# Pre-norm attention block followed by a routed feed-forward layer

A Trainium2 kernel in Tile, and a series of changes to it. Each change is traced through the code, then its result is given.

The kernel processes eight batches of 512 rows by 256 columns: normalization, 16-head attention, output projection, a second normalization, a top-2 router weight and a GELU feed-forward layer. Large operands are split into a high and a low part, and TensorE multiplies three of the four part products. The main loop walks 128 steps of two query tiles each and runs side work from a table `units` at the positions "a", "e", "b" and "d" of a step; a final loop does the feed-forward layer with the last batch's remaining work woven in. `Ordered` chains the instructions issued through it on each engine in the order the code issues them, so a wait can close a circle only through tile slots. Tags such as `stage` (6 slots), `xn` (1), `xnT` (2) and `hl` (4) are shared by tiles of successive phases.

## The inputs

The reference program's inputs, by name, type and shape:

~~~text
L0_attn_x: float32 [8, 512, 256]
L0_attn_gamma: float32 [256]
L0_attn_w_qkv: float32 [256, 3072]
L0_attn_w_out: float32 [1024, 256]
L0_ffn_router_w: float32 [256, 8]
L0_ffn_w1: float32 [256, 1024]
L0_ffn_b1: float32 [1024]
L0_ffn_w2: float32 [1024, 256]
L0_ffn_b2: float32 [256]
~~~

## The kernel

This version passes the check below.

~~~python
from contextlib import ExitStack
from math import log
import concourse.bass as bass
import concourse.tile as tile
from concourse import mybir
from concourse.bass import ts
from concourse.masks import make_identity
from concourse._compat import with_exitstack
F32 = mybir.dt.float32
F32R = mybir.dt.float32r
F16 = mybir.dt.float16
U32 = mybir.dt.uint32
AF = mybir.ActivationFunctionType
ALU = mybir.AluOpType
AX = mybir.AxisListType
PSUM = bass.MemoryType.PSUM
DRAM = bass.MemoryType.DRAM
HEADS = 16
DH = 64
LN_EPS = 1e-5
NORM_EPS = 1e-12
P = 128
LAG = 4
RING = 2
VW = 130
WARM = 80
EARLY = 6
XB = 3
class Ordered:
    def __init__(self, tc, engine, on=False):
        self.tc, self.engine, self.on, self.last = tc, engine, on, None
    def __getattr__(self, name):
        method = getattr(self.engine, name)
        def issue(*args, **kw):
            i = method(*args, **kw)
            if self.on:
                if self.last is not None:
                    self.tc.add_manual_dep(
                        i.ins, self.last.name,
                        mybir.DependencyInfo(
                            mybir.DependencyClass.NoSync, mybir.DependencyReason.DATA
                        ),
                        reason="order",
                    )
            self.last = i.ins
            return i
        return issue
class Core:
    def __init__(self, tc):
        nc = tc.nc
        self.tensor = Ordered(tc, nc.tensor, True)
        self.vector, self.scalar = Ordered(tc, nc.vector), Ordered(tc, nc.scalar)
        self.gpsimd, self.sync = Ordered(tc, nc.gpsimd), Ordered(tc, nc.sync)
    def keep_order(self, on):
        for e in (self.vector, self.scalar, self.gpsimd, self.sync):
            e.on = on
@with_exitstack
def preln_block(
    ctx: ExitStack,
    tc: tile.TileContext,
    x: bass.AP,
    gamma: bass.AP,
    w_qkv: bass.AP,
    w_out: bass.AP,
    router_w: bass.AP,
    w1: bass.AP,
    b1: bass.AP,
    w2: bass.AP,
    b2: bass.AP,
    out: bass.AP,
):
    nc = Core(tc)
    nc.keep_order(True)
    B, S, D = x.shape
    INNER = HEADS * DH
    NE = router_w.shape[1]
    NF = w1.shape[1] // P
    NT = S // P
    NC = D // P
    NP = HEADS // 2
    NTA = B * NT
    const = ctx.enter_context(tc.tile_pool(name="const", bufs=1))
    stat = ctx.enter_context(tc.tile_pool(name="stat", bufs=1))
    tiny = ctx.enter_context(tc.tile_pool(name="tiny", bufs=3))
    stage = ctx.enter_context(tc.tile_pool(name="stage", bufs=6))
    dram = ctx.enter_context(tc.tile_pool(name="dram", bufs=1, space=DRAM))
    xr = x.rearrange("b (t p) d -> b p t d", p=P)
    outr = out.rearrange("b (t p) d -> b p t d", p=P)
    xs = {}
    def load_x(b, queues=(nc.sync,)):
        xs[b] = const.tile([P, NT, D], F32, tag="x", name=f"x{b}", bufs=XB)
        for i, q in enumerate(queues):
            rows = ts(i, NT // len(queues))
            q.dma_start(out=xs[b][:, rows, :], in_=xr[b][:, rows, :])
    def staged(name, src, eng, shape=(NC, 512)):
        t = stage.tile([P, *shape], F32, tag="stage", name=name)
        eng.dma_start(out=t, in_=src)
        return t
    wqkv_r = w_qkv.rearrange("(c p) f -> p c f", p=P)
    load_x(0, (nc.sync, nc.scalar))
    gam = const.tile([P, NC], F32, name="gam")
    nc.sync.dma_start(out=gam, in_=gamma.rearrange("(c p) -> p c", p=P))
    raw = {}
    for name, off, eng in (
        ("q0", 0, nc.scalar), ("k0", INNER, nc.sync), ("v0", 2 * INNER, nc.sync),
        ("v1", 2 * INNER + 512, nc.sync), ("q1", 512, nc.sync), ("k1", INNER + 512, nc.sync),
    ):
        raw[name] = staged(f"w_{name}", wqkv_r[:, :, off : off + 512], eng)
    for b in range(1, XB):
        load_x(b)
    w_r = const.tile([P, NC, NE], F32, name="w_r")
    b_1 = const.tile([P, NF], F32, name="b_1")
    b_2 = const.tile([P, D], F32, name="b_2")
    def load_small():
        nc.sync.dma_start(out=w_r, in_=router_w.rearrange("(c p) e -> p c e", p=P))
        nc.sync.dma_start(out=b_1, in_=b1.rearrange("(c p) -> p c", p=P))
        nc.sync.dma_start(out=b_2, in_=b2.partition_broadcast(P))
    ident = const.tile([P, P], F32, name="ident")
    make_identity(tc.nc, ident)
    halves = const.tile([P, 2, NT], F32, name="halves")
    nc.vector.memset(halves[:, 0, :], -0.5)
    nc.vector.memset(halves[:, 1, :], 0.5)
    ones = const.tile([P, P], F32R, name="ones")
    nc.vector.memset(ones.bitcast(F32), 1.0)
    gam1 = const.tile([P, NC], F32, name="gam1")
    first = const.tile([P, 1], F32, name="first")
    nc.scalar.activation(first, ones[:, 0:1].bitcast(F32), AF.Exp)
    wqk = [const.tile([P, NC, 2, INNER], F32R, tag=f"big{i}", name=f"wqk{i}") for i in range(2)]
    wr = const.tile([P, NC, 2 * NE], F32R, name="wr")
    def split(hi, lo, src, eng):
        nc.scalar.copy(hi, src)
        return lambda: eng.tensor_tensor(lo, src, hi.bitcast(F32), ALU.subtract)
    def part_qk(n, half, c):
        hi, lo = (w[:, c, "qk".index(n), ts(half, 512)] for w in wqk)
        return hi, lo, raw[f"{n}{half}"][:, c]
    x2d = [dram.tile([P, NT, D], F32, tag=f"x2_{b}", name=f"x2_{b}") for b in range(B)]
    yTd = [dram.tile([P, NC, 2, S], F32, tag=f"yT_{b}", name=f"yT_{b}") for b in range(B)]
    comb = stat.tile([P, B, NT], F32, name="comb")
    with ExitStack() as att:
        work = att.enter_context(tc.tile_pool(name="work", bufs=1))
        e_p = att.enter_context(tc.tile_pool(name="e", bufs=3))
        hl_p = att.enter_context(tc.tile_pool(name="hl", bufs=4))
        o_p = att.enter_context(tc.tile_pool(name="o", bufs=2))
        ps_s = att.enter_context(tc.tile_pool(name="ps_s", bufs=2, space=PSUM))
        ps_o = att.enter_context(tc.tile_pool(name="ps_o", bufs=1, space=PSUM))
        ps_m = att.enter_context(tc.tile_pool(name="ps_m", bufs=3, space=PSUM))
        QK = [
            [work.tile([P, 2, S], F32R, tag=f"{n}{r}", name=f"{n}{r}") for n in ("QT", "KT")]
            for r in range(RING)
        ]
        VT = [work.tile([P, HEADS, VW], F16, tag=f"VT{r}", name=f"VT{r}") for r in range(NT)]
        wv = [work.tile([P, NC, INNER], F32R, tag=f"wv{i}", name=f"wv{i}") for i in range(2)]
        wo = [work.tile([P, NP, D], F32R, tag=f"wo{i}", name=f"wo{i}") for i in range(2)]
        xnT, O, OT, po, hT = {}, {}, {}, {}, {}
        made = {}
        def done(*what):
            made[what] = made.get(what, 0) + 1
        def need(n, *what):
            assert made.get(what, 0) == n, (what, made.get(what))
        def bank(name):
            return ps_m.tile([P, S], F32, tag="pm", name=name)
        scales, wsq = {}, {}
        def square_wv(c, j):
            if j not in wsq:
                wsq[j] = stage.tile([P, NC, 512], F32R, tag="stage", name=f"wsq{j}")
            nc.scalar.activation(
                wsq[j][:, c, :], raw[f"v{j}"][:, c, :], AF.Square, scale=gam1[:, c : c + 1]
            )
        def sum_wv(j):
            pn = bank(f"pn{j}")
            for i in range(4):
                for c in range(NC):
                    nc.tensor.matmul(
                        pn[:, 2 * i : 2 * i + 2], wsq[j][:, c, ts(i, P)], ones[:, 0:2],
                        start=(c == 0 and i == 0), stop=(c == NC - 1), skip_group_check=True,
                    )
            return None, lambda: find_scales(j, pn[:, 0:8].rearrange("p (i two) -> p i two", two=2))
        def find_scales(j, pn):
            v = nc.vector
            n2 = stat.tile([P, 4], F32, name=f"n2_{j}")
            v.tensor_scalar(n2, pn[:, :, 0], 1e-30, 1e36, ALU.max, ALU.min)
            u = stat.tile([P, 4], U32, name=f"u_{j}")
            v.tensor_scalar(u, n2.bitcast(U32), 23, None, ALU.logical_shift_right)
            v.tensor_scalar(u, u, 3, None, ALU.add)
            v.tensor_scalar(u, u, 1, None, ALU.logical_shift_right)
            s = stat.tile([P, 4], U32, name=f"s_{j}")
            v.tensor_scalar(s, u, -1, 202, ALU.mult, ALU.add)
            si = stat.tile([P, 4], U32, name=f"si_{j}")
            v.tensor_scalar(si, u, 52, None, ALU.add)
            v.tensor_scalar(s, s, 23, None, ALU.logical_shift_left)
            v.tensor_scalar(si, si, 23, None, ALU.logical_shift_left)
            scales[j] = s.bitcast(F32), si.bitcast(F32)
        diag = {}
        def place_scales(j):
            diag[j] = stage.tile([P, 4, P], F32R, tag="stage", name=f"dg{j}")
            for i in range(4):
                nc.scalar.activation(
                    diag[j][:, i, :], ident, AF.Copy, scale=scales[j][0][:, i : i + 1]
                )
        def spread_scales(j):
            ps = bank(f"ps{j}")
            for i in range(4):
                nc.tensor.matmul(ps[:, ts(i, P)], ones, diag[j][:, i, :], start=True, stop=True)
            return None, lambda: [scale_wv(c, j, ps) for c in range(NC)]
        def scale_wv(c, j, ps):
            rv = raw[f"v{j}"][:, c, :]
            nc.vector.tensor_tensor(rv, rv, ps, ALU.mult)
            done("scaled", c, j)
        def split_qk1(n, c, eng):
            split(*part_qk(n, 1, c), eng)()
            done("wqk")
        def split_wv(c, j, eng):
            need(1, "scaled", c, j)
            cols = ts(j, 512)
            split(wv[0][:, c, cols], wv[1][:, c, cols], raw[f"v{j}"][:, c, :], eng)()
            done("wv", j)
        raw_o = {}
        def load_wo(j):
            wo_r = w_out.rearrange("(c p) d -> p c d", p=P)
            raw_o[j] = staged(f"w_o{j}", wo_r[:, ts(j, 4), :], nc.sync, (4, D))
        def split_wo(k):
            t, f = raw_o[k // 4][:, k % 4, :], scales[k // 4][1][:, k % 4 : k % 4 + 1]
            hi, lo = wo[0][:, k, :], wo[1][:, k, :]
            nc.scalar.activation(hi, t, AF.Copy, scale=f)
            nc.gpsimd.tensor_scalar(t, t, f, None, ALU.mult)
            nc.gpsimd.tensor_tensor(lo, t, hi.bitcast(F32), ALU.subtract)
            done("wo", k // 4)
        def split_wr():
            split(wr[:, :, 0:NE], wr[:, :, NE : 2 * NE], w_r, nc.vector)()
            done("wr")
        norm1, norm2 = {}, {}
        def new_norm(norm, b, tag):
            norm[b] = [tiny.tile([P, NT], F32, tag=f"{n}{tag}", name=n) for n in ("nm", "ssq")]
        def square(nm, ssq, xt, t):
            sq = e_p.tile([P, D], F32, tag="sq", name="sq", bufs=1)
            c = slice(t, t + 1)
            nc.scalar.activation(sq, xt[:, t, :], AF.Square, bias=nm[:, c], accum_out=ssq[:, c])
        def sums1(b, t):
            if b not in norm1:
                norm1[b] = [tiny.tile([P, NT, 2], F32, tag="mv", name="mv")]
            stats = tiny.tile([P, 6], F32, tag="stats", name="stats")
            nc.vector.bn_stats(stats, xs[b][:, t, :])
            nc.vector.bn_aggr(norm1[b][0][:, t, :], stats)
        def scale1(b):
            var = norm1[b][0][:, :, 1]
            t = tiny.tile([P, 2, NT], F32, tag="pow1", name="pow1")
            nc.vector.tensor_scalar_add(t[:, 0, :], var, LN_EPS)
            nc.vector.tensor_scalar(t[:, 1, :], var, float(D), 1e-30, ALU.mult, ALU.max)
            nc.gpsimd.tensor_tensor(t, t, halves, ALU.pow)
            norm1[b] += [None, t[:, 1, :], t[:, 0, :]]
        def scale1_rest(b):
            norm, rstd = norm1[b][2:]
            nc.vector.tensor_mul(norm, norm, rstd)
            nc.vector.tensor_scalar_max(norm, norm, NORM_EPS)
            nc.vector.reciprocal(norm, norm)
            nc.vector.scalar_tensor_tensor(norm, rstd, float(D) ** 0.5, norm, ALU.mult, ALU.mult)
        xn = {}
        def normalize(norm, b, t, tag):
            if t == 0:
                xn[tag, b] = work.tile([P, NT, D], F32, tag="xn", name=f"{tag}{b}")
            nm, _, sc = norm[b][:3]
            done("xn", tag, b)
            c = slice(t, t + 1)
            mean, op = (nm[:, t, 0:1], ALU.subtract) if tag == "x" else (nm[:, c], ALU.add)
            eng = nc.vector if (tag, b) == ("x", 0) else nc.gpsimd
            eng.tensor_scalar(
                xn[tag, b][:, t, :], xs[b][:, t, :], mean, sc[:, c], op, ALU.mult
            )
        def transpose_x(b, c):
            if c == 0:
                xnT[b] = work.tile([P, NC, 2, S], F32R, tag="xnT", bufs=2, name=f"xnT{b}")
            pt = bank("pt")
            need(NT, "xn", "x", b)
            for t in range(NT):
                nc.tensor.transpose(pt[:, ts(t, P)], xn["x", b][:, t, ts(c, P)], ident)
            g = gam1[:, c : c + 1]
            hi, lo = xnT[b][:, c, 0, :], xnT[b][:, c, 1, :]
            return (
                lambda: nc.scalar.activation(hi, pt, AF.Copy, scale=g),
                lambda: (
                    nc.vector.scalar_tensor_tensor(
                        lo, pt, g, hi.bitcast(F32), ALU.mult, ALU.subtract
                    ),
                    done("xnT", b),
                ),
            )
        PARTS = ((0, 0), (1, 0), (0, 1))
        def make_v(b, t, j):
            pm = bank("pv")
            need(NC, "xnT", b)
            need(NC, "wv", j)
            assert b == 0 or made.get(("pv", b - 1), 0) >= 16 * (j + 1)
            k = 0
            for c in range(NC):
                for i, m in PARTS:
                    nc.tensor.matmul(
                        pm, xnT[b][:, c, i, ts(t, P)], wv[m][:, c, ts(j, 512)],
                        start=(k == 0), stop=(k == 3 * NC - 1),
                    )
                    k += 1
            vt = VT[t][:, 8 * j : 8 * j + 8, :]
            src = pm.rearrange("p (h e) -> p h e", e=DH)
            return (
                lambda: nc.scalar.copy(vt[:, :, 0:DH], src),
                lambda: (
                    nc.vector.tensor_tensor(
                        vt[:, :, DH + 2 : VW], src, vt[:, :, 0:DH], ALU.subtract
                    ),
                    done("v", b, j),
                ),
            )
        def project_qk(pair, n):
            b, p = divmod(pair, NP)
            need(NC, "xnT", b)
            if p >= NP // 2:
                need(2 * NC, "wqk")
            pm = bank("pqk")
            for k in range(3 * NC):
                c, (i, m) = k // 3, PARTS[k % 3]
                nc.tensor.matmul(
                    pm, wqk[m][:, c, n, ts(p, P)], xnT[b][:, c, i, :],
                    start=(k == 0), stop=(k == 3 * NC - 1),
                )
            dst = QK[pair % RING][n]
            hi, lo, scale = dst[:, 0, :], dst[:, 1, :], (DH**-0.5, 1.0)[n]
            return (
                lambda: nc.scalar.activation(hi, pm, AF.Copy, scale=scale),
                lambda: (
                    nc.vector.scalar_tensor_tensor(
                        lo, pm, scale, hi.bitcast(F32), ALU.mult, ALU.subtract
                    ),
                    done("qk", pair),
                ),
            )
        def scores(n):
            pair, t = divmod(n, NT)
            need(2, "qk", pair)
            q, k = QK[pair % RING]
            ps = ps_s.tile([P, 2, S], F32, tag="ps", name="ps")
            for j, (i, m) in enumerate(PARTS):
                for h in range(2):
                    r = ts(h, DH)
                    nc.tensor.matmul(
                        ps[:, h, :], q[r, i, ts(t, P)], k[r, m, :], start=(j == 0), stop=(j == 2)
                    )
            mx = tiny.tile([P, 2], F32, tag="mx", name="mx", bufs=4)
            e = e_p.tile([P, 2, S], F32, tag="e", name="e")
            hl = hl_p.tile([P, 2, 2, S], F16, tag="hl", name="hl")
            hT[n] = hl_p.tile([P, 2, 2, NT, P], F16, tag="hT", name="hT")
            def top():
                nc.vector.tensor_reduce(mx, ps, AX.X, ALU.max, negate=True)
            def exp():
                for h in range(2):
                    nc.scalar.activation(e[:, h, :], ps[:, h, :], AF.Exp, bias=mx[:, h : h + 1])
            def high():
                nc.scalar.copy(hl[:, 0], e)
            def low():
                for h in range(2):
                    nc.gpsimd.tensor_tensor(hl[:, 1, h], e[:, h, :], hl[:, 0, h], ALU.subtract)
                nc.sync.dma_start(
                    out=hT[n].rearrange("p i h c q -> p (i h c) q"),
                    in_=hl.rearrange("p i h s -> p (i h s)"),
                    transpose=True,
                )
            return top, exp, high, low
        def weigh(n):
            pair, t = divmod(n, NT)
            b, p = divmod(pair, NP)
            need(NT, "v", b, p // 4)
            done("pv", b)
            if t % 2 == 0:
                po[n // 2] = ps_o.tile([P, 2, 2, DH + 1], F32, tag="po", name="po")
            dst, a = po[n // 2][:, t % 2], hT.pop(n)
            for h in range(2):
                for c in range(NT):
                    v = VT[c][:, 2 * p + h, :]
                    for i, w, m in ((0, v[:, 0 : DH + 1], DH + 1), (0, v[:, DH + 2 : VW], DH),
                                    (1, v[:, 0 : DH + 1], DH + 1)):
                        nc.tensor.matmul(
                            dst[:, h, 0:m], a[:, i, h, c, :], w,
                            start=(t % 2 == 0 and h == 0 and c == 0 and i == 0 and m == DH + 1),
                            stop=(t % 2 == 1 and h == 1 and c == NT - 1 and i == 1),
                            skip_group_check=True,
                        )
        def divide(k):
            pair, t = k // 2, k % 2 * 2
            rden = tiny.tile([P, 2, 2, 1], F32, tag="rden", name="rden")
            nc.vector.reciprocal(rden, po[k][:, :, :, DH : DH + 1])
            if t == 0:
                O[pair] = o_p.tile([P, NT, 2, DH], F32, tag="O", name=f"O{pair}")
            nc.vector.tensor_tensor(
                O[pair][:, t : t + 2], po.pop(k)[:, :, :, 0:DH],
                rden.to_broadcast([P, 2, 2, DH]), ALU.mult,
            )
            done("O", pair)
        def transpose_o(pair):
            need(2, "O", pair)
            pt = bank("pot")
            o = O.pop(pair).rearrange("p t h d -> p t (h d)")
            for t in range(NT):
                nc.tensor.transpose(pt[:, ts(t, P)], o[:, t, :], ident)
            OT[pair] = stage.tile([P, 2, S], F32R, tag="stage", name=f"OT{pair}")
            hi, lo = OT[pair][:, 0, :], OT[pair][:, 1, :]
            return (
                lambda: nc.scalar.copy(hi, pt),
                lambda: (
                    nc.vector.tensor_tensor(lo, pt, hi.bitcast(F32), ALU.subtract),
                    done("o", pair // 4),
                ),
            )
        def project(b, half, t):
            pm = bank("pp")
            need(NP // 2, "o", 2 * b + half)
            need(NP // 2, "wo", half)
            k = 0
            for p in range(half * NP // 2, (half + 1) * NP // 2):
                o = OT[b * NP + p]
                for i, m in PARTS:
                    nc.tensor.matmul(
                        pm[:, :D], o[:, i, ts(t, P)], wo[m][:, p, :],
                        start=(k == 0), stop=(k == 3 * NP // 2 - 1),
                    )
                    k += 1
            xt = xs[b][:, t, :]
            if half == 0:
                return None, lambda: nc.vector.tensor_tensor(xt, pm[:, :D], xt, ALU.add)
            if t == 0:
                new_norm(norm2, b, 2)
            nm = norm2[b][0][:, t : t + 1]
            def add():
                nc.vector.scalar_tensor_tensor(
                    xt, pm[:, :D], 1.0, xt, ALU.mult, ALU.add, accum_out=nm
                )
                nc.vector.tensor_scalar_mul(nm, nm, -1.0 / D)
                if t == NT - 1:
                    nc.gpsimd.dma_start(out=x2d[b], in_=xs[b])
            return None, add
        def square2(b, t):
            square(*norm2[b][:2], xs[b], t)
        def scale2(b):
            t = tiny.tile([P, NT], F32, tag="pow2", name="pow2")
            nc.vector.tensor_scalar(t, norm2[b][1], 1.0 / D, LN_EPS, ALU.mult, ALU.add)
            nc.gpsimd.tensor_tensor(t, t, halves[:, 0, :], ALU.pow)
            norm2[b].append(t)
        yTs, lgT = {}, {}
        def transpose_y(b, c):
            py = bank("py")
            need(NT, "xn", "y", b)
            for t in range(NT):
                nc.tensor.transpose(py[:, ts(t, P)], xn["y", b][:, t, ts(c, P)], ident)
            yT = stage.tile([P, 2, S], F32R, tag="stage", name=f"yT{b}_{c}")
            yTs[b, c] = yT
            hi, lo = yT[:, 0, :], yT[:, 1, :]
            def high():
                nc.scalar.copy(hi, py)
            def low():
                nc.vector.tensor_tensor(lo, py, hi.bitcast(F32), ALU.subtract)
                done("yT", b)
                nc.gpsimd.dma_start(out=yTd[b][:, c], in_=yT.bitcast(F32))
            return high, low
        def router_logits(b):
            pl = bank("pl")
            need(NC, "yT", b)
            need(1, "wr")
            for c in range(NC):
                yT = yTs.pop((b, c))
                nc.tensor.matmul(
                    pl[0 : 2 * NE, :], wr[:, c, :], yT[:, 0, :],
                    start=(c == 0), stop=False, skip_group_check=True,
                )
                nc.tensor.matmul(
                    pl[0:NE, :], wr[:, c, 0:NE], yT[:, 1, :],
                    start=False, stop=(c == NC - 1), skip_group_check=True,
                )
            lgT[b] = e_p.tile([2 * NE, S], F32, tag="sq", name="lgT", bufs=1)
            return lambda: nc.scalar.copy(lgT[b], pl[0 : 2 * NE, :]), None
        def transpose_logits(b):
            pr = bank("pr")
            for t in range(NT):
                nc.tensor.transpose(
                    pr[:, ts(t, 2 * NE)], lgT[b][:, ts(t, P)], ident[0 : 2 * NE, 0 : 2 * NE]
                )
            lg = tiny.tile([P, NT, 2 * NE], F32, tag="lg", name="lg")
            lgs[b] = lg
            return None, lambda: nc.vector.tensor_copy(lg, pr[:, 0 : NT * 2 * NE])
        lgs = {}
        def route(b):
            prob = tiny.tile([P, NT, NE], F32, tag="prob", name="prob")
            one = tiny.tile([P, NT, 1], F32, tag="one", name="one")
            best = tiny.tile([P, NT, 8], F32, tag="best", name="best")
            tops, v = best[:, :, 0:2], nc.vector
            ones8 = one.to_broadcast([P, NT, NE])
            def best_of(t):
                v.max(best[:, t, :], prob[:, t, :])
            return [
                lambda: v.tensor_tensor(
                    prob, lgs[b][:, :, 0:NE], lgs[b][:, :, NE : 2 * NE], ALU.add
                ),
                lambda: v.tensor_reduce(one, prob, AX.X, ALU.max),
                lambda: v.tensor_tensor(prob, prob, ones8, ALU.subtract),
                lambda: nc.scalar.activation(prob, prob, AF.Exp),
                lambda: v.tensor_reduce(one, prob, AX.X, ALU.add),
                lambda: v.reciprocal(one, one),
                lambda: v.tensor_tensor(prob, prob, ones8, ALU.mult),
                lambda: [best_of(t) for t in range(NT)],
                lambda: v.tensor_reduce(one, tops, AX.X, ALU.add),
                lambda: v.reciprocal(one, one),
                lambda: v.tensor_tensor(tops, tops, one.to_broadcast([P, NT, 2]), ALU.mult),
                lambda: v.tensor_reduce(comb[:, b, :], tops, AX.X, ALU.add),
            ]
        routes = {}
        def route_step(b, k):
            if k == 0:
                routes[b] = route(b)
            routes[b][k]()
        def both(fn, *args):
            for part in fn(*args):
                if part is not None:
                    part()
        cold = e_p.tile([P, 256], F16, tag="sq", name="cold", bufs=1)
        nc.gpsimd.memset(cold, 0.0)
        warm = bank("warm")
        for i in range(WARM):
            nc.tensor.matmul(warm[:, 0:256], cold[:, 0:P], cold, start=True, stop=True)
        for r in range(NT):
            nc.gpsimd.memset(VT[r][:, :, DH : DH + 2], 1.0)
        for t in range(NT):
            sums1(0, t)
        nc.vector.tensor_scalar_add(gam1, gam, 1.0)
        scale1(0)
        lows = [split(*part_qk("q", 0, c), nc.vector) for c in range(NC)]
        for low in lows:
            low()
        scale1_rest(0)
        for t in range(NT):
            normalize(norm1, 0, t, "x")
        lows = [split(*part_qk("k", 0, c), nc.vector) for c in range(NC)]
        for c in range(NC):
            square_wv(c, 0)
        parts = [transpose_x(0, c) for c in range(NC)]
        for high, _ in parts:
            high()
        for _, low in parts:
            low()
        for low in lows:
            low()
        _, scales0 = sum_wv(0)
        parts = [project_qk(0, n) for n in range(2)]
        scales0()
        for high, low in parts:
            high()
            low()
        place_scales(0)
        lows = [spread_scales(0)[1]]
        NS = B * NP * NT
        units = {}
        def at(step, pos, fn, *args):
            units.setdefault((step, pos), []).append((fn, args))
        for c in range(NC):
            at(0, "e", split_wv, c, 0, nc.gpsimd)
            at(1, "d", square_wv, c, 1)
            at(3, "d", split_qk1, "q", c, nc.gpsimd)
            at(3, "d", split_qk1, "k", c, nc.gpsimd)
            at(4, "d", split_wv, c, 1, nc.gpsimd)
        at(2, "b", sum_wv, 1)
        at(3, "d", place_scales, 1)
        at(4, "a", spread_scales, 1)
        at(3, "d", load_small)
        for j in range(2):
            at(5 + j, "d", load_wo, j)
        at(4, "d", split_wr)
        for k in range(NP):
            at(7 + k // 2, "d", split_wo, k)
        for b in range(B):
            s0 = 16 * b
            for p in range(NP):
                at(s0 + 2 * p - 2, "a", project_qk, b * NP + p, 0)
                at(s0 + 2 * p - 2, "a", project_qk, b * NP + p, 1)
                if (b, p) != (B - 1, NP - 1):
                    at(s0 + 2 * p + 4, "b", transpose_o, b * NP + p)
            for t in range(NT):
                at(s0 + (13, 13, 15, 15)[t], "a", project, b, 0, t)
                at(s0 + (3, 3, 9, 9)[t] if b else (5, 5, 7, 9)[t], "a", make_v, b, t, 1)
                at(s0 + (-5, -5, 1, 1)[t] if b else 1, "a", make_v, b, t, 0)
            if b + 1 < B:
                at(s0 + 2, "d", scale1, b + 1)
                at(s0 + 4, "d", scale1_rest, b + 1)
                for t in range(NT):
                    at(s0 + (21, 21, 23, 23)[t], "a", project, b, 1, t)
                    at(s0 + 21 + t, "d", square2, b, t)
                    at(s0 + t // 2, "d", sums1, b + 1, t)
                    at(s0 + 4 + t // 2, "d", normalize, norm1, b + 1, t, "x")
                at(s0 + 25, "d", scale2, b)
                for t in range(NT):
                    at(s0 + 27 + t // 2, "d", normalize, norm2, b, t, "y")
                if b + XB < B:
                    at(s0 + 30, "d", load_x, b + XB)
                for c in range(NC):
                    at(s0 + 31 + 2 * c, "b", transpose_y, b, c)
                    at(s0 + 7 + 2 * c, "b", transpose_x, b + 1, c)
                at(s0 + 35, "b", router_logits, b)
                at(s0 + 37, "b", transpose_logits, b)
                for k in range(12):
                    at(s0 + (39, 40, 42)[(k > 3) + (k > 7)], "d", route_step, b, k)
        del units[-2, "a"]
        def run(step, pos):
            later = []
            for fn, args in units.pop((step, pos), []):
                parts = fn(*args)
                if parts and pos != "d":
                    later.append(parts)
            return later
        def finish(later):
            for parts in later:
                for part in parts:
                    if part is not None:
                        part()
        yT, x2, hs, res, ffn_w, ffn_raw, wide = {}, {}, {}, {}, {}, {}, {}
        def load_w(n, j):
            if n not in ffn_w:
                shape = [P, 2, NC, NF * P] if n == 1 else [P, 2, NF, D]
                ffn_w[n] = const.tile(shape, F32R, tag=f"big{n - 1}", name=f"w{n}s")
            if n == 1:
                if j == 0:
                    ffn_raw[n] = work.tile([P, 2, NC, 512], F32, tag="xnT", bufs=2, name="w_1")
                t = ffn_raw[n][:, j]
                src = w1.rearrange("(c p) f -> p c f", p=P)[:, :, ts(j, 512)]
            else:
                if j == 0:
                    t = const.tile([P, NT, D], F32, tag="x", name="w_20", bufs=XB)
                else:
                    t = stage.tile([P, NT, D], F32, tag="stage", name="w_21")
                src = w2.rearrange("(c p) d -> p c d", p=P)[:, ts(j, 4), :]
            nc.sync.dma_start(out=t, in_=src)
            ffn_raw[n, j] = t
        def split_w(n, j, i):
            w, t = ffn_w[n], ffn_raw[n, j]
            if n == 1:
                split(w[:, 0, i, ts(j, 512)], w[:, 1, i, ts(j, 512)], t[:, i, :], nc.gpsimd)()
            else:
                r, q = slice(4 * j + 2 * i, 4 * j + 2 * i + 2), slice(2 * i, 2 * i + 2)
                split(w[:, 0, r, :], w[:, 1, r, :], t[:, q, :], (nc.gpsimd, nc.vector)[j])()
        def load_y(b):
            yT[b] = []
            both_c = work.tile([P, NC, 2, S], F32R, tag="xnT", bufs=2, name=f"y_{b}")
            for c in range(NC):
                t = both_c[:, c]
                nc.sync.dma_start(out=t.bitcast(F32), in_=yTd[b][:, c])
                yT[b].append(t)
        def load_x2(b):
            x2[b] = hl_p.tile([P, NT, D], F32, tag="hl", name=f"x2s_{b}")
            nc.sync.dma_start(out=x2[b], in_=x2d[b])
        def expand(b, f):
            if f < NT and b % 2 == 0:
                if f % 2 == 0:
                    wide[b, f // 2] = work.tile(
                        [P, 2, 2, S], F32R, tag=f"wv{f // 2}", name=f"h{b}_{f}"
                    )
                t = wide[b, f // 2][:, f % 2]
            elif f < NT:
                t = work.tile([P, 2, S], F32R, tag=f"VT{f}", name=f"h{b}_{f}")
            elif b % 2:
                t = hl_p.tile([P, 2, S], F32R, tag="hT", name=f"h{b}_{f}")
            else:
                tag = f"{('QT', 'KT')[f % 2]}{(f - NT) // 2}"
                t = work.tile([P, 2, S], F32R, tag=tag, name=f"h{b}_{f}")
            hs[b, f] = t[:, 0, :], t[:, 1, :]
            ph = ps_s.tile([P, 2, S], F32, tag="ps", name="ph")[:, 0, :]
            k = 0
            for c in range(NC):
                for i, m in PARTS:
                    nc.tensor.matmul(
                        ph, ffn_w[1][:, m, c, ts(f, P)], yT[b][c][:, i, :],
                        start=(k == 0), stop=(k == 3 * NC - 1),
                    )
                    k += 1
            h = e_p.tile([P, S], F32, tag="e", name="h")
            hi, lo = hs[b, f]
            def gelu():
                for dst in (h, hi):
                    nc.scalar.activation(dst, ph, AF.Gelu_apprx_tanh, bias=b_1[:, f : f + 1])
            return gelu, lambda: nc.vector.tensor_tensor(lo, h, hi.bitcast(F32), ALU.subtract)
        def contract(b, t):
            if t == 0:
                res[b] = hl_p.tile([P, NT, D], F32, tag="hl", name=f"res{b}")
            pf = bank("pf")
            k = 0
            for f in range(NF):
                for i, m in PARTS:
                    nc.tensor.matmul(
                        pf[:, :D], hs[b, f][i][:, ts(t, P)], ffn_w[2][:, m, f, :],
                        start=(k == 0), stop=(k == 3 * NF - 1),
                    )
                    k += 1
            r = res[b][:, t, :]
            nc.vector.tensor_tensor(r, pf[:, :D], b_2, ALU.add)
            nc.vector.scalar_tensor_tensor(
                r, r, comb[:, b, t : t + 1], x2[b][:, t, :], ALU.mult, ALU.add
            )
            nc.sync.dma_start(out=outr[b][:, t, :], in_=r)
        ND = NS // 2
        for j in range(2):
            at(ND - 8, "d", load_w, 1, j)
            at(ND - 5 + 5 * j, "d", load_w, 2, j)
            for i in range(2):
                at(ND - 4 + j, "d", split_w, 1, j, i)
                at(ND - 2 + 4 * j, "d", split_w, 2, j, i)
        at(ND - 4, "d", load_y, 0)
        for f in range(EARLY):
            at(ND + f // 2, "a", expand, 0, f)
        def take_lows():
            for low in lows:
                low()
            lows.clear()
        def take_highs(groups):
            for high, low in groups:
                if high is not None:
                    high()
                if low is not None:
                    lows.append(low)
        for d in range(ND + LAG // 2 + 1):
            steps = [scores(n) for n in (2 * d, 2 * d + 1)] if d < ND else []
            for top, _, _, _ in steps:
                top()
            take_lows()
            groups = run(d, "a")
            for _, exp, _, _ in steps:
                exp()
            run(d, "e")
            take_highs(groups)
            take_lows()
            for _, _, high, low in steps:
                high()
                low()
            w = 2 * d - LAG
            if 0 <= w < NS:
                weigh(w)
                weigh(w + 1)
                divide(w // 2)
            take_highs(run(d, "b"))
            run(d, "d")
        take_lows()
        for d in range(ND + LAG // 2 + 1, ND + 30):
            for pos in "aebd":
                finish(run(d, pos))
        b = B - 1
        tail = []
        for t in range(NT):
            tail += [(both, project, b, 1, t), None]
        tail += [(square2, b, t) for t in range(NT)] + [(scale2, b), None, None]
        tail += [(normalize, norm2, b, t, "y") for t in range(NT)] + [None, None]
        for c in range(NC):
            tail += [(both, transpose_y, b, c), None]
        tail += [(both, router_logits, b), None, None, (both, transpose_logits, b), None]
        tail += [(route_step, b, k) for k in range(12)]
        nc.scalar.activation(first, ones[:, 0:1].bitcast(F32), AF.Gelu_apprx_tanh)
        later = expand(0, EARLY)
        both(transpose_o, B * NP - 1)
        finish([later])
        def step(fn, *args):
            fn(*args)
            if tail:
                item = tail.pop(0)
                if item is not None:
                    item[0](*item[1:])
        for bb in range(B + 1):
            for k in range(NT):
                for f in (2 * k, 2 * k + 1) if bb < B else ():
                    if bb or f > EARLY:
                        step(both, expand, bb, f)
                if bb > 0:
                    step(contract, bb - 1, k)
                if bb < B and k == 0:
                    load_x2(bb)
                if bb + 1 < B and k == 1:
                    load_y(bb + 1)
        assert not units, units
_INS = [
    "L0_attn_x", "L0_attn_gamma", "L0_attn_w_qkv", "L0_attn_w_out", "L0_ffn_router_w",
    "L0_ffn_w1", "L0_ffn_b1", "L0_ffn_w2", "L0_ffn_b2",
]
_OUTS = [((8, 512, 256), "float32")]
def kernel(**inputs):
    import numpy as _np
    import concourse.bacc as _bacc
    import concourse.tile as _tile
    from concourse import mybir as _mybir
    from concourse.bass_utils import run_bass_kernel_spmd as _run
    nc = _bacc.Bacc("TRN2", target_bir_lowering=False, num_devices=1)
    arrays, args = {}, []
    for name in _INS:
        a = _np.ascontiguousarray(inputs[name])
        arrays[f"in_{name}_dram"] = a
        args.append(
            nc.dram_tensor(
                f"in_{name}_dram", a.shape, _mybir.dt.from_np(a.dtype), kind="ExternalInput"
            ).ap()
        )
    for i, (shape, dtype) in enumerate(_OUTS):
        dt = _mybir.dt.from_np(_np.dtype(dtype))
        args.append(nc.dram_tensor(f"out_{i}_dram", shape, dt, kind="ExternalOutput").ap())
    with _tile.TileContext(nc, schedule_with_timeline_sim=True) as tc:
        preln_block(tc, *args)
    r = _run(nc, [arrays], core_ids=[0])
    got = tuple(r.results[0][f"out_{i}_dram"] for i in range(len(_OUTS)))
    return got[0]
~~~

## The check

Each version is built for the chip and then run in the instruction-level simulator with its race detector on. The run must end, and the outputs must be finite and agree with the reference within bounds. A version can fail by a data race (a PSUM bank conflict among them), a semaphore race, a deadlock, NaN or inf, wrong values, a read of memory that it has not written, or a refusal by the build. The simulator fills memory that was never written with NaN and refuses most reads of bytes that still belong to an earlier tile. Tile gives a tile its slot at its first write; tiles of one tag take their slots in the order in which the code first writes them, while other ready work may be reordered; a deadlock over slots is found when the kernel is built.

## Change 1, to the kernel above

~~~diff
--- before.py
+++ after.py
@@ -24,7 +24,7 @@
 RING = 2
 VW = 130
 WARM = 80
-EARLY = 6
+EARLY = 3
 XB = 3
 class Ordered:
     def __init__(self, tc, engine, on=False):
@@ -222,8 +222,7 @@
             t, f = raw_o[k // 4][:, k % 4, :], scales[k // 4][1][:, k % 4 : k % 4 + 1]
             hi, lo = wo[0][:, k, :], wo[1][:, k, :]
             nc.scalar.activation(hi, t, AF.Copy, scale=f)
-            nc.gpsimd.tensor_scalar(t, t, f, None, ALU.mult)
-            nc.gpsimd.tensor_tensor(lo, t, hi.bitcast(F32), ALU.subtract)
+            nc.gpsimd.scalar_tensor_tensor(lo, t, f, hi.bitcast(F32), ALU.mult, ALU.subtract)
             done("wo", k // 4)
         def split_wr():
             split(wr[:, :, 0:NE], wr[:, :, NE : 2 * NE], w_r, nc.vector)()
~~~

The change lowers EARLY from 6 to 3 and replaces split_wo's two GpSimd instructions with a single nc.gpsimd.scalar_tensor_tensor that computes lo from the unscaled t. Two things are to be checked: whether GpSimd accepts scalar_tensor_tensor with these operands and yields t times f minus hi, and whether the early units, expand(0, EARLY) and the test f > EARLY issue each expand(0, f) once, in slot order.

`split_wo` runs from `at(7 + k // 2, "d", split_wo, k)`, so step 7 issues it for k = 0. `Ordered.__getattr__` forwards the name to the GpSimd engine unchanged, with tensor `t`, pointer scalar `f` of shape [P, 1] and tensor `hi.bitcast(F32)`. The formula is right: `ALU.mult` then `ALU.subtract` is t times f minus hi. The engine is not. A `scalar_tensor_tensor` is a VectorE instruction, and the Trainium skill's "VectorE: DVE Perf Modes" treats it with the Vector instructions. Every other use in the kernel, in `scale1_rest`, `transpose_x`, `project_qk`, `project` and `contract`, is on `nc.vector`. The Pool engine has no such instruction, so building the first call is refused.

The early units give f = 0 and 1 at step 128 and f = 2 at step 129. `expand(0, EARLY)` gives f = 3, in the second half of `wide[0, 1]`, and `f > EARLY` leaves 4 to 7. Each f occurs once and in order, but the build stops 121 steps earlier, at `split_wo`.

Verdict: the build refuses it.

Result: the version was refused by the build.

~~~text
ValueError: I-1199: Engine Pool is invalid for TensorScalarPtr instruction. Must be DVE. A scalar_tensor_tensor runs only on the Vector engine (DVE), and the compiler refuses the program. Use nc.vector.scalar_tensor_tensor
  line 740, in preln_block: run(d, "d")
  line 608, in run: parts = fn(*args)
  line 225, in split_wo: nc.gpsimd.scalar_tensor_tensor(lo, t, f, hi.bitcast(F32), ALU.mult, ALU.subtract)
  line 35, in issue: i = method(*args, **kw)
~~~

## Change 2, to the kernel above

~~~diff
--- before.py
+++ after.py
@@ -219,11 +219,9 @@
             wo_r = w_out.rearrange("(c p) d -> p c d", p=P)
             raw_o[j] = staged(f"w_o{j}", wo_r[:, ts(j, 4), :], nc.sync, (4, D))
         def split_wo(k):
-            t, f = raw_o[k // 4][:, k % 4, :], scales[k // 4][1][:, k % 4 : k % 4 + 1]
-            hi, lo = wo[0][:, k, :], wo[1][:, k, :]
-            nc.scalar.activation(hi, t, AF.Copy, scale=f)
-            nc.gpsimd.tensor_scalar(t, t, f, None, ALU.mult)
-            nc.gpsimd.tensor_tensor(lo, t, hi.bitcast(F32), ALU.subtract)
+            t = raw_o[k // 4][:, k % 4, :]
+            nc.vector.tensor_scalar(t, t, scales[k // 4][1][:, k % 4 : k % 4 + 1], None, ALU.mult)
+            split(wo[0][:, k, :], wo[1][:, k, :], t, nc.vector)()
             done("wo", k // 4)
         def split_wr():
             split(wr[:, :, 0:NE], wr[:, :, NE : 2 * NE], w_r, nc.vector)()
~~~

The change makes split_wo scale t in place on VectorE and then call split, so the ScalarE copy and a VectorE subtraction both read the scaled tile. Two things are to be checked: whether hi and lo both derive from t scaled exactly once by its factor, and whether the new VectorE and ScalarE instructions at steps 7 to 10 wait only on work earlier in the kept orders.

`load_wo` stages `raw_o[0]` at step 5 and `raw_o[1]` at step 6, and each k from 0 to 7 has its own row `k % 4` of one of them. One call per k issues one in-place `nc.vector.tensor_scalar`, the only write to that row after the load. `split` then issues `nc.scalar.copy(hi, src)` and the subtraction of `hi` from `src`, both reading the row after that write. The factor is an exponent shifted left by 23, a power of two, so hi and lo sum to t scaled once.

At step 6 "d" the `stage` tag holds OT0, OT1, w_o0 and w_o1, 4 of 6 slots, so neither load waits on later work. The VectorE scale waits on its load and on `find_scales`, issued in the prologue for j = 0 and in step 3's `take_lows` for j = 1. The ScalarE copy waits on that scale, and the subtraction on that copy. Each wait points at an instruction issued earlier, so the kept orders close no circle. `project` first reads `wo` at step 13, after all eight splits.

Verdict: it passes the check.

Result: the version passed the check.

## Change 3, on top of change 2

~~~diff
--- before.py
+++ after.py
@@ -23,8 +23,8 @@
 LAG = 4
 RING = 2
 VW = 130
-WARM = 80
-EARLY = 6
+WARM = 40
+EARLY = 3
 XB = 3
 class Ordered:
     def __init__(self, tc, engine, on=False):
@@ -260,8 +260,7 @@
             done("xn", tag, b)
             c = slice(t, t + 1)
             mean, op = (nm[:, t, 0:1], ALU.subtract) if tag == "x" else (nm[:, c], ALU.add)
-            eng = nc.vector if (tag, b) == ("x", 0) else nc.gpsimd
-            eng.tensor_scalar(
+            nc.vector.tensor_scalar(
                 xn[tag, b][:, t, :], xs[b][:, t, :], mean, sc[:, c], op, ALU.mult
             )
         def transpose_x(b, c):
@@ -527,12 +526,12 @@
         nc.vector.tensor_scalar_add(gam1, gam, 1.0)
         scale1(0)
         lows = [split(*part_qk("q", 0, c), nc.vector) for c in range(NC)]
+        lows += [split(*part_qk("k", 0, c), nc.gpsimd) for c in range(NC)]
         for low in lows:
             low()
         scale1_rest(0)
         for t in range(NT):
             normalize(norm1, 0, t, "x")
-        lows = [split(*part_qk("k", 0, c), nc.vector) for c in range(NC)]
         for c in range(NC):
             square_wv(c, 0)
         parts = [transpose_x(0, c) for c in range(NC)]
@@ -540,26 +539,22 @@
             high()
         for _, low in parts:
             low()
-        for low in lows:
-            low()
         _, scales0 = sum_wv(0)
-        parts = [project_qk(0, n) for n in range(2)]
+        for n in range(2):
+            both(project_qk, 0, n)
         scales0()
-        for high, low in parts:
-            high()
-            low()
         place_scales(0)
-        lows = [spread_scales(0)[1]]
         NS = B * NP * NT
         units = {}
         def at(step, pos, fn, *args):
             units.setdefault((step, pos), []).append((fn, args))
+        at(0, "a", spread_scales, 0)
         for c in range(NC):
-            at(0, "e", split_wv, c, 0, nc.gpsimd)
+            at(0, "d", split_wv, c, 0, (nc.vector, nc.gpsimd)[c])
             at(1, "d", square_wv, c, 1)
-            at(3, "d", split_qk1, "q", c, nc.gpsimd)
-            at(3, "d", split_qk1, "k", c, nc.gpsimd)
-            at(4, "d", split_wv, c, 1, nc.gpsimd)
+            at(3, "d", split_qk1, "q", c, nc.vector)
+            at(3, "d", split_qk1, "k", c, (nc.vector, nc.gpsimd)[c])
+            at(4, "d", split_wv, c, 1, (nc.vector, nc.gpsimd)[c])
         at(2, "b", sum_wv, 1)
         at(3, "d", place_scales, 1)
         at(4, "a", spread_scales, 1)
@@ -624,20 +619,19 @@
                 t = ffn_raw[n][:, j]
                 src = w1.rearrange("(c p) f -> p c f", p=P)[:, :, ts(j, 512)]
             else:
-                if j == 0:
-                    t = const.tile([P, NT, D], F32, tag="x", name="w_20", bufs=XB)
-                else:
-                    t = stage.tile([P, NT, D], F32, tag="stage", name="w_21")
+                pool, tag = ((const, "x"), (work, "xn"))[j]
+                bufs = {"bufs": XB} if j == 0 else {}
+                t = pool.tile([P, NT, D], F32, tag=tag, name=f"w_2{j}", **bufs)
                 src = w2.rearrange("(c p) d -> p c d", p=P)[:, ts(j, 4), :]
             nc.sync.dma_start(out=t, in_=src)
             ffn_raw[n, j] = t
         def split_w(n, j, i):
             w, t = ffn_w[n], ffn_raw[n, j]
             if n == 1:
-                split(w[:, 0, i, ts(j, 512)], w[:, 1, i, ts(j, 512)], t[:, i, :], nc.gpsimd)()
+                split(w[:, 0, i, ts(j, 512)], w[:, 1, i, ts(j, 512)], t[:, i, :], nc.vector)()
             else:
                 r, q = slice(4 * j + 2 * i, 4 * j + 2 * i + 2), slice(2 * i, 2 * i + 2)
-                split(w[:, 0, r, :], w[:, 1, r, :], t[:, q, :], (nc.gpsimd, nc.vector)[j])()
+                split(w[:, 0, r, :], w[:, 1, r, :], t[:, q, :], nc.vector)()
         def load_y(b):
             yT[b] = []
             both_c = work.tile([P, NC, 2, S], F32R, tag="xnT", bufs=2, name=f"y_{b}")
@@ -698,14 +692,16 @@
             nc.sync.dma_start(out=outr[b][:, t, :], in_=r)
         ND = NS // 2
         for j in range(2):
-            at(ND - 8, "d", load_w, 1, j)
-            at(ND - 5 + 5 * j, "d", load_w, 2, j)
-            for i in range(2):
-                at(ND - 4 + j, "d", split_w, 1, j, i)
-                at(ND - 2 + 4 * j, "d", split_w, 2, j, i)
-        at(ND - 4, "d", load_y, 0)
+            at(ND - 6, "d", load_w, 1, j)
+            at(ND - 5 + 6 * j, "d", load_w, 2, j)
+        for n in (1, 2):
+            for j in range(2):
+                for i in range(2):
+                    at(ND - 2 + j + (n - 1) * (1 + j), "d", split_w, n, j, i)
+        at(ND - 1, "d", load_y, 0)
         for f in range(EARLY):
-            at(ND + f // 2, "a", expand, 0, f)
+            at(ND + f // 2, "b", expand, 0, f)
+        lows = []
         def take_lows():
             for low in lows:
                 low()
@@ -724,7 +720,6 @@
             groups = run(d, "a")
             for _, exp, _, _ in steps:
                 exp()
-            run(d, "e")
             take_highs(groups)
             take_lows()
             for _, _, high, low in steps:
@@ -739,7 +734,7 @@
             run(d, "d")
         take_lows()
         for d in range(ND + LAG // 2 + 1, ND + 30):
-            for pos in "aebd":
+            for pos in "abd":
                 finish(run(d, pos))
         b = B - 1
         tail = []
~~~

The change moves normalization and most splits to VectorE, reorders the prologue, places w_21 under tag xn, and reschedules the FFN weight loads and early expands. Two things are to be checked: whether w_21 is first written only after transpose_y of batch B-2 has been issued for both chunks, and whether spread_scales, scale_wv and split_wv at step 0 precede make_v at step 1.

For batch 6, s0 is 96. Its y tile is written into the single `xn` slot at steps 123 and 124, and `transpose_y` reads it at 127 "b" and 129 "b". `at(ND - 5 + 6 * j, "d", load_w, 2, j)` puts w_21's load at 129 "d", and a step runs "b" ahead of "d". TensorE reaches the second of those transposes after `weigh(254)` and `weigh(255)`, whose `hT` transfers were issued on `nc.sync` at step 127, ahead of the load. So the slot is freed by work that is not behind w_21. The splits of w_21 are registered after its load at the same step, and the next `xn` tile, y7, comes in the tail.

At step 0, `spread_scales` is the first "a" unit, and its low part enters `lows` through `take_highs(groups)`. The following `take_lows()` runs `scale_wv` for both c, which satisfies `need(1, "scaled", c, j)` when `split_wv` runs at 0 "d". Its bank and the two of `project_qk` make three, the size of `ps_m`. `make_v` is issued at 1 "a", where `need(NC, "wv", j)` finds two.

Verdict: it passes the check.

Result: the version passed the check.

## Change 4, on top of change 3

~~~diff
--- before.py
+++ after.py
@@ -576,16 +576,14 @@
                 at(s0 + (3, 3, 9, 9)[t] if b else (5, 5, 7, 9)[t], "a", make_v, b, t, 1)
                 at(s0 + (-5, -5, 1, 1)[t] if b else 1, "a", make_v, b, t, 0)
             if b + 1 < B:
-                at(s0 + 2, "d", scale1, b + 1)
-                at(s0 + 4, "d", scale1_rest, b + 1)
                 for t in range(NT):
                     at(s0 + (21, 21, 23, 23)[t], "a", project, b, 1, t)
                     at(s0 + 21 + t, "d", square2, b, t)
-                    at(s0 + t // 2, "d", sums1, b + 1, t)
-                    at(s0 + 4 + t // 2, "d", normalize, norm1, b + 1, t, "x")
+                    at(s0 + 2 + t // 2, "d", sums1, b + 1, t)
+                    at(s0 + 5, "d", normalize, norm1, b + 1, t, "x")
                 at(s0 + 25, "d", scale2, b)
                 for t in range(NT):
-                    at(s0 + 27 + t // 2, "d", normalize, norm2, b, t, "y")
+                    at(s0 + 25 + t // 2, "d", normalize, norm2, b, t, "y")
                 if b + XB < B:
                     at(s0 + 30, "d", load_x, b + XB)
                 for c in range(NC):
@@ -594,7 +592,9 @@
                 at(s0 + 35, "b", router_logits, b)
                 at(s0 + 37, "b", transpose_logits, b)
                 for k in range(12):
-                    at(s0 + (39, 40, 42)[(k > 3) + (k > 7)], "d", route_step, b, k)
+                    at(s0 + 38 + k // 4, "d", route_step, b, k)
+                at(s0 + 4, "d", scale1, b + 1)
+                at(s0 + 4, "d", scale1_rest, b + 1)
         del units[-2, "a"]
         def run(step, pos):
             later = []
@@ -693,11 +693,11 @@
         ND = NS // 2
         for j in range(2):
             at(ND - 6, "d", load_w, 1, j)
-            at(ND - 5 + 6 * j, "d", load_w, 2, j)
+            at(ND - 5, "d", load_w, 2, j)
         for n in (1, 2):
             for j in range(2):
                 for i in range(2):
-                    at(ND - 2 + j + (n - 1) * (1 + j), "d", split_w, n, j, i)
+                    at(ND - 2 + j + (n - 1), "d", split_w, n, j, i)
         at(ND - 1, "d", load_y, 0)
         for f in range(EARLY):
             at(ND + f // 2, "b", expand, 0, f)
~~~

The change retimes the norm and routing units, and moves the load of w_21 to ND - 5 and its splits to ND. Two things are to be checked: whether the xn slot w_21 needs can be released without waiting on work queued behind its nc.sync load, and whether scale1 and scale1_rest at s0 + 4 fall between sums1 and normalize.

`normalize(norm2, 6, t, "y")` now writes y6 into the only `xn` slot at steps 121 and 122, since s0 is 96. `transpose_y` reads y6 on TensorE at 127 "b" and 129 "b". `at(ND - 5, "d", load_w, 2, j)` issues w_21's load, that slot's next first write, on `nc.sync` at 123 "d". The load therefore waits for TensorE to pass step 129.

Behind it in the kept order of `nc.sync` stand the transposing transfers of step 124, which write `hT[248]` and `hT[249]`, and those of step 125. Their four sources fill all 4 `hl` slots, so ScalarE's copy into a fifth `hl` tile at step 126 waits too. TensorE issues `weigh(248)` at step 126, which needs `hT[248]`, and `transpose_y` is ordered behind it. The circle is closed: w_21's load waits for `transpose_y`, that for `weigh(248)`, that for the transfer of step 124, and that for the load.

`scale1` and `scale1_rest` at s0 + 4 do fall between `sums1` at s0 + 2 and s0 + 3 and `normalize` at s0 + 5, which changes nothing here.

Verdict: it deadlocks.

Result: the version deadlocked.

~~~text
DeadlockException: Deadlock detected!
Tile w_21_14985 (needed by I-14986, InstDMACopy from kernel.py::35) is waiting for a slot of tag 'xn' of pool 'work' (bufs=1); all of that tag's slots are held by y6_14770.
Tile hl_15227 (needed by I-15246, InstTensorCopy from kernel.py::35) is waiting for a slot of tag 'hl' (without tag= or offset=, a tile's tag is its name) of pool 'hl' (bufs=4); all of that tag's slots are held by hl_14996, hl_15007, hl_15110, hl_15121.
If the tiles on a line above must be live at the same time, raise bufs= for their tag or give some of them another tag.
  line 795, in kernel: with _tile.TileContext(nc, schedule_with_timeline_sim=True) as tc:
~~~

## Change 5, on top of change 3

~~~diff
--- before.py
+++ after.py
@@ -82,7 +82,7 @@
     const = ctx.enter_context(tc.tile_pool(name="const", bufs=1))
     stat = ctx.enter_context(tc.tile_pool(name="stat", bufs=1))
     tiny = ctx.enter_context(tc.tile_pool(name="tiny", bufs=3))
-    stage = ctx.enter_context(tc.tile_pool(name="stage", bufs=6))
+    stage = ctx.enter_context(tc.tile_pool(name="stage", bufs=7))
     dram = ctx.enter_context(tc.tile_pool(name="dram", bufs=1, space=DRAM))
     xr = x.rearrange("b (t p) d -> b p t d", p=P)
     outr = out.rearrange("b (t p) d -> b p t d", p=P)
@@ -576,16 +576,14 @@
                 at(s0 + (3, 3, 9, 9)[t] if b else (5, 5, 7, 9)[t], "a", make_v, b, t, 1)
                 at(s0 + (-5, -5, 1, 1)[t] if b else 1, "a", make_v, b, t, 0)
             if b + 1 < B:
-                at(s0 + 2, "d", scale1, b + 1)
-                at(s0 + 4, "d", scale1_rest, b + 1)
                 for t in range(NT):
                     at(s0 + (21, 21, 23, 23)[t], "a", project, b, 1, t)
                     at(s0 + 21 + t, "d", square2, b, t)
-                    at(s0 + t // 2, "d", sums1, b + 1, t)
-                    at(s0 + 4 + t // 2, "d", normalize, norm1, b + 1, t, "x")
+                    at(s0 + 2 + t // 2, "d", sums1, b + 1, t)
+                    at(s0 + 5, "d", normalize, norm1, b + 1, t, "x")
                 at(s0 + 25, "d", scale2, b)
                 for t in range(NT):
-                    at(s0 + 27 + t // 2, "d", normalize, norm2, b, t, "y")
+                    at(s0 + 25 + t // 2, "d", normalize, norm2, b, t, "y")
                 if b + XB < B:
                     at(s0 + 30, "d", load_x, b + XB)
                 for c in range(NC):
@@ -594,7 +592,9 @@
                 at(s0 + 35, "b", router_logits, b)
                 at(s0 + 37, "b", transpose_logits, b)
                 for k in range(12):
-                    at(s0 + (39, 40, 42)[(k > 3) + (k > 7)], "d", route_step, b, k)
+                    at(s0 + 38 + k // 4, "d", route_step, b, k)
+                at(s0 + 4, "d", scale1, b + 1)
+                at(s0 + 4, "d", scale1_rest, b + 1)
         del units[-2, "a"]
         def run(step, pos):
             later = []
~~~

The change gives the stage pool a seventh buffer and retimes sums1, scale1, both normalizations and the routing steps. Two things are to be checked: whether all SBUF pools open together fit in a partition's usable bytes with the extra 4 KiB stage slot, and whether xn passes between the x and y normalizations only after transpose_x and transpose_y have read it.

The Trainium skill's "SBUF — State Buffer" leaves 208 KiB usable per partition: 224 less 16 of descriptor scratch. In `const`, the `x` tag takes 3 × 4 KiB, `big0` and `big1` 16 each, and `b_2`, `ident` and `ones` 2 together, which is 46. `stage` with seven 4 KiB slots takes 28. `work` takes 16 for QT and KT, 4 × 4160 B = 16.25 for VT, 16 for `wv`, 16 for `wo`, 4 for `xn` and 16 for `xnT`: 84.25. `e` takes 12 plus 2 for `sq`, which is 14, and `hl` takes 16 for `hl` and 16 for `hT`, which is 32.

These sum to 204.25 KiB, with every tile of `tiny` and `stat` still uncounted, so less than 3.75 KiB is left. Pool `o` needs two slots of NT × 2 × DH × 4 B = 2 KiB, which is 4 KiB, and cannot be placed.

The `xn` hand-over holds: x is read at s0 + 7 and s0 + 9 "b", y(b - 1) is written at s0 + 9 "d" and read up to s0 + 17, and the next x comes at s0 + 21. The build fails on space alone.

Verdict: the build refuses it.

Result: the version was refused by the build.

~~~text
ValueError: Not enough space for pool "o" with 4 kb per partition, max_allocated=0 in MemoryType.SB. There was 0.5 kb per partition left
  Pool allocated at kernel.py:143
  line 796, in kernel: preln_block(tc, *args)
~~~

## Change 6, to the kernel above

~~~diff
--- before.py
+++ after.py
@@ -221,9 +221,8 @@
         def split_wo(k):
             t, f = raw_o[k // 4][:, k % 4, :], scales[k // 4][1][:, k % 4 : k % 4 + 1]
             hi, lo = wo[0][:, k, :], wo[1][:, k, :]
-            nc.scalar.activation(hi, t, AF.Copy, scale=f)
             nc.gpsimd.tensor_scalar(t, t, f, None, ALU.mult)
-            nc.gpsimd.tensor_tensor(lo, t, hi.bitcast(F32), ALU.subtract)
+            split(hi, lo, t, nc.gpsimd)()
             done("wo", k // 4)
         def split_wr():
             split(wr[:, :, 0:NE], wr[:, :, NE : 2 * NE], w_r, nc.vector)()
~~~

The change makes split_wo scale t in place on GpSimd first, then call split, so ScalarE copies hi from the scaled tile rather than applying f itself. Two things are to be checked: whether hi and lo sum to t times f with one scaling only, and whether ScalarE's new wait on GpSimd closes no cycle with GpSimd's waits on ScalarE under the kept orders.

Row `t` of `raw_o` is written by its load and then once by `nc.gpsimd.tensor_scalar(t, t, f, None, ALU.mult)`. `split(hi, lo, t, nc.gpsimd)()` follows: `nc.scalar.copy(hi, src)` rounds the scaled row into hi, and GpSimd's `tensor_tensor` writes scaled t minus hi into lo. ScalarE no longer takes `scale=f`, so f enters once. It is built as `(u + 52) << 23`, a power of two, so the scaling loses no bits and hi plus lo is t times f.

For one k the waits form a chain: GpSimd scale, ScalarE copy, GpSimd subtraction. The copy waits on the scale, which is ahead of the subtraction on GpSimd, and the subtraction waits on the copy. The scale of k + 1 is ordered after the subtraction of k, and ScalarE's copy of k + 1 after its copy of k, so the chains of the eight k follow one another. Ahead of them stand the exponentials, copies and subtractions that step 7 issues before position "d", which wait only on earlier instructions. No edge points forward. All operands lie in SBUF, which GpSimd can access.

Verdict: it passes the check.

Result: the version passed the check.

## Change 7, on top of change 3

~~~diff
--- before.py
+++ after.py
@@ -260,7 +260,8 @@
             done("xn", tag, b)
             c = slice(t, t + 1)
             mean, op = (nm[:, t, 0:1], ALU.subtract) if tag == "x" else (nm[:, c], ALU.add)
-            nc.vector.tensor_scalar(
+            eng = nc.vector if (tag, b) == ("x", 0) else nc.gpsimd
+            eng.tensor_scalar(
                 xn[tag, b][:, t, :], xs[b][:, t, :], mean, sc[:, c], op, ALU.mult
             )
         def transpose_x(b, c):
~~~

The change returns every normalization except the x normalization of batch 0 from VectorE to GpSimd. Two things are to be checked: whether each GpSimd normalize can complete in its kept order before transpose_x or transpose_y reads xn, and whether the xn slot passes between the last scheduled y tile, w_21 and the tail's y tile without a circular wait.

`normalize` reads `xs[b]`, the mean and the scale, and writes `xn`, all in SBUF, which GpSimd reaches. For batch b + 1, `scale1_rest` is registered ahead of `normalize` at s0 + 4, two normalizations follow there and two at s0 + 5, and `transpose_x` comes at s0 + 7. For y, `scale2` is at s0 + 25, the normalizations at s0 + 27 and s0 + 28, and `transpose_y` at s0 + 31 and s0 + 33. Ahead of them on GpSimd stand the `hl` subtractions of those steps, which wait on ScalarE copies issued earlier. GpSimd thus never waits on an instruction that follows it in the code.

With s0 = 96, y6 is written at 123 and 124 and read at 127 "b" and 129 "b". w_21's load follows at 129 "d". TensorE comes to the second read after `weigh(255)`, whose `hT` transfer was issued at step 127, ahead of the load on `nc.sync`. `split_w(2, 1, i)` reads w_21 at 129 "d", and y7's GpSimd writes in the tail follow those reads. Each slot passes to a later write only.

Verdict: it passes the check.

Result: the version passed the check.

## Change 8, to the kernel above

~~~diff
--- before.py
+++ after.py
@@ -24,7 +24,7 @@
 RING = 2
 VW = 130
 WARM = 80
-EARLY = 6
+EARLY = 3
 XB = 3
 class Ordered:
     def __init__(self, tc, engine, on=False):
@@ -222,8 +222,7 @@
             t, f = raw_o[k // 4][:, k % 4, :], scales[k // 4][1][:, k % 4 : k % 4 + 1]
             hi, lo = wo[0][:, k, :], wo[1][:, k, :]
             nc.scalar.activation(hi, t, AF.Copy, scale=f)
-            nc.gpsimd.tensor_scalar(t, t, f, None, ALU.mult)
-            nc.gpsimd.tensor_tensor(lo, t, hi.bitcast(F32), ALU.subtract)
+            nc.gpsimd.scalar_tensor_tensor(lo, t, f, hi.bitcast(F32), ALU.mult, ALU.subtract)
             done("wo", k // 4)
         def split_wr():
             split(wr[:, :, 0:NE], wr[:, :, NE : 2 * NE], w_r, nc.vector)()
@@ -626,10 +625,9 @@
                 t = ffn_raw[n][:, j]
                 src = w1.rearrange("(c p) f -> p c f", p=P)[:, :, ts(j, 512)]
             else:
-                if j == 0:
-                    t = const.tile([P, NT, D], F32, tag="x", name="w_20", bufs=XB)
-                else:
-                    t = stage.tile([P, NT, D], F32, tag="stage", name="w_21")
+                pool, tag = ((const, "x"), (work, "xn"))[j]
+                bufs = {"bufs": XB} if j == 0 else {}
+                t = pool.tile([P, NT, D], F32, tag=tag, name=f"w_2{j}", **bufs)
                 src = w2.rearrange("(c p) d -> p c d", p=P)[:, ts(j, 4), :]
             nc.sync.dma_start(out=t, in_=src)
             ffn_raw[n, j] = t
@@ -701,11 +699,11 @@
         ND = NS // 2
         for j in range(2):
             at(ND - 8, "d", load_w, 1, j)
-            at(ND - 5 + 5 * j, "d", load_w, 2, j)
+            at(ND - 5 + 6 * j, "d", load_w, 2, j)
             for i in range(2):
                 at(ND - 4 + j, "d", split_w, 1, j, i)
-                at(ND - 2 + 4 * j, "d", split_w, 2, j, i)
-        at(ND - 4, "d", load_y, 0)
+                at(ND - 2 + 3 * j, "d", split_w, 2, j, i)
+        at(ND - 3, "d", load_y, 0)
         for f in range(EARLY):
             at(ND + f // 2, "a", expand, 0, f)
         def take_lows():
~~~

The change lowers EARLY to 3, fuses split_wo's GpSimd arithmetic into scalar_tensor_tensor, places w_21 under tag xn, and shifts its load, its splits and load_y. Two things are to be checked: whether GpSimd accepts scalar_tensor_tensor with these operands, and whether w_21 is loaded at ND + 1 after the last transpose_y read of xn and before split_w reads it.

`split_wo` is first issued at step 7, position "d", for k = 0. Its last arithmetic line is now `nc.gpsimd.scalar_tensor_tensor(lo, t, f, hi.bitcast(F32), ALU.mult, ALU.subtract)`, with two SBUF tensors and a [P, 1] pointer scalar. The operands fit the instruction and the formula t times f minus hi is right. But `scalar_tensor_tensor` exists on VectorE alone; the kernel's other uses, such as those in `scale1_rest` and `contract`, are all `nc.vector`. `Ordered` passes the call straight to the Pool engine, which cannot take the instruction, so the build is refused there, in the first `split_wo`.

For w_21, batch 6 has s0 = 96, so y6 is read by `transpose_y` at 127 "b" and 129 "b". `at(ND - 5 + 6 * j, "d", load_w, 2, j)` gives 129 "d" for j = 1, after the second read. `split_w(2, 1, i)` at ND - 2 + 3 is also 129 "d" and is registered after the load. That place is in order, yet the code of step 129 is never issued, because step 7 already stops the build.

Verdict: the build refuses it.

Result: the version was refused by the build.

~~~text
ValueError: I-1199: Engine Pool is invalid for TensorScalarPtr instruction. Must be DVE. A scalar_tensor_tensor runs only on the Vector engine (DVE), and the compiler refuses the program. Use nc.vector.scalar_tensor_tensor
  line 739, in preln_block: run(d, "d")
  line 608, in run: parts = fn(*args)
  line 225, in split_wo: nc.gpsimd.scalar_tensor_tensor(lo, t, f, hi.bitcast(F32), ALU.mult, ALU.subtract)
  line 35, in issue: i = method(*args, **kw)
~~~
